# A change to a kernel

A Trainium2 kernel in raw Bass. Each change is traced through the code before it is run; then its result is given, and at the end why.

## The inputs

From the reference program:

~~~python
kernel_name = 'mk_adj_preln_d2_adj_r2_4ba3f4'
_drawn_inputs = setup_inputs
def setup_inputs(seed: int=0):
    np.random.seed(seed)
    _w = jnp.asarray
    def _rec_inputs():
        import jax
        import jax.numpy as jnp
        _gk = jax.random.key(seed)
        x = -0.0005207 + 1.001 * jax.random.normal(jax.random.fold_in(_gk, 1), (4096, 128), jnp.float32)
        _a = jax.random.bernoulli(jax.random.fold_in(_gk, 2), 0.000488281, (4096, 4096))
        adj = _a.astype(jnp.int32)
        return (x, adj)
    x, adj = _rec_inputs()
    def _L0_gnn_setup():
        import jax, jax.numpy as jnp
        import numpy as np
        N, IN_DIM, OUT_DIM = (4096, 128, 128)
        NEG_INF = -1000000000.0
        key = jax.random.key(seed)
        k1, k2, k3, k4 = jax.random.split(key, 4)
        X = jax.random.normal(k1, (N, IN_DIM), dtype=jnp.float32)
        A = jax.random.randint(k2, (N, N), 0, 2).astype(jnp.int32)
        W_fc = jax.random.normal(k3, (IN_DIM, OUT_DIM), dtype=jnp.float32) * (1.0 / np.sqrt(IN_DIM))
        b_fc = jnp.zeros((OUT_DIM,), dtype=jnp.float32)
        w_att = jax.random.normal(k4, (2 * OUT_DIM,), dtype=jnp.float32) * (1.0 / np.sqrt(2 * OUT_DIM))
        b_att = jnp.zeros((), dtype=jnp.float32)
        return {'X': X, 'A': A, 'W_fc': W_fc, 'b_fc': b_fc, 'w_att': w_att, 'b_att': b_att}
    _L0_gnn_all = _L0_gnn_setup()
    _L0_gnn_in = {k: v for k, v in _L0_gnn_all.items() if k in ('W_fc', 'b_fc', 'w_att', 'b_att')}
    del _L0_gnn_all
    def _L1_gnn_setup():
        import jax, jax.numpy as jnp
        import numpy as np
        NUM_HEADS = 4
        ALPHA = 0.2
        NEG_INF = -9000000000000000.0
        LN_EPS = 1e-05
        key = jax.random.key(seed)
        k_x, k_adj, k_W, k_a, k_g, k_b = jax.random.split(key, 6)
        N, Fin, Fout = (2048, 128, 128)
        head_dim = Fout // NUM_HEADS
        x = jax.random.normal(k_x, (N, Fin), dtype=jnp.float32)
        adj = jax.random.randint(k_adj, (N, N), 0, 2, dtype=jnp.int32)
        lim_W = 1.414 * np.sqrt(6.0 / (Fin + Fout))
        W = jax.random.uniform(k_W, (Fin, Fout), jnp.float32, -lim_W, lim_W)
        lim_a = 1.414 * np.sqrt(6.0 / (2 * head_dim + 1))
        a = jax.random.uniform(k_a, (2 * head_dim, 1), jnp.float32, -lim_a, lim_a)
        gamma = jax.random.normal(k_g, (Fout,), dtype=jnp.float32) * 0.1 + 1.0
        beta = jax.random.normal(k_b, (Fout,), dtype=jnp.float32) * 0.1
        return {'x': x, 'adj': adj, 'W': W, 'a': a, 'gamma': gamma, 'beta': beta}
    _L1_gnn_all = _L1_gnn_setup()
    _L1_gnn_in = {k: v for k, v in _L1_gnn_all.items() if k in ('W', 'a', 'gamma', 'beta')}
    del _L1_gnn_all
    return {'x': x, 'adj': adj, 'L0_gnn_W_fc': _L0_gnn_in['W_fc'], 'L0_gnn_b_fc': _L0_gnn_in['b_fc'], 'L0_gnn_w_att': _L0_gnn_in['w_att'], 'L0_gnn_b_att': _L0_gnn_in['b_att'], 'L1_gnn_W': _L1_gnn_in['W'], 'L1_gnn_a': _L1_gnn_in['a'], 'L1_gnn_gamma': _L1_gnn_in['gamma'], 'L1_gnn_beta': _L1_gnn_in['beta']}
def setup_inputs(seed=0):
    import zlib
    import numpy as np
    out = dict(_drawn_inputs(seed))
    spreads = {'L0_gnn_b_fc': (0.0, 0.1)}
    factors = {}
    for name, (base, spread) in spreads.items():
        noise = np.random.default_rng([zlib.crc32(name.encode()), seed]).standard_normal(out[name].shape)
        drawn = base * np.exp(spread * noise) if base else spread * noise
        out[name] = jnp.asarray(drawn.astype(out[name].dtype))
    for name, factor in factors.items():
        out[name] = (out[name] * factor).astype(out[name].dtype)
    return out
~~~

## The kernel

This version passes the check below. Parts that the changes do not touch are left out, as marked.

~~~python
import concourse.bass as bass
from concourse import mybir
from contextlib import ExitStack
def gnn_two_layers(nc, x, adj, w_fc, b_fc, w_att, b_att, w1, a1, gamma, beta, out):
    f32 = mybir.dt.float32
    bf16 = mybir.dt.bfloat16
    f16 = mybir.dt.float16
    f8 = mybir.dt.float8e4
    i32 = mybir.dt.int32
    u32 = mybir.dt.uint32
    u16 = mybir.dt.uint16
    i8 = mybir.dt.int8
# ... lines 13 to 15 left out
    AX = mybir.AxisListType.X
    N, D = x.shape
    P = 128
    NB = N // P
    NT = NB // 2
    HEADS = 4
    DH = D // HEADS
    C0 = D + 1
    W0 = 3 * C0 + 1
    C1 = DH + 1
    W1 = 3 * C1
    E0, E1 = D + 2, D + 2 * HEADS
    HALF = N // 2
# ... lines 29 to 32 left out
    BANK = 512
# ... lines 34 to 36 left out
    x1_dram = nc.dram_tensor("x1_rows", (P, NT, 2 * D), f32, kind="Internal").ap()
    si_dram = nc.dram_tensor("si_rows", (HEADS * NB, P), f32, kind="Internal").ap()
    ctx = ExitStack()
    with ctx:
        def sb(name, shape, dt):
            return ctx.enter_context(nc.sbuf_tensor(name, shape, dt))
        def sem(name):
            return ctx.enter_context(nc.semaphore(name))
# ... lines 45 to 61 left out
        hx = sb("hx", [P, NB, E1], f32)
        arena_a = sb("arena_a", [P, 40960], u8)
        stage = [part(arena_a, q * 8192, [HALF], i32) for q in range(4)]
        mask = [part(arena_a, 32768 + q * 2048, [HALF], u8) for q in range(2)]
# ... lines 66 to 75 left out
        v0_parts = v0[:, :, 0:3 * C0].rearrange("p j (c s) -> p j c s", s=3)
        xin = part(arena_b, 0, [NB, D], f32)
# ... lines 78 to 81 left out
        raw0 = part(arena_b, 18432, [NB, 6], f32)
# ... lines 83 to 90 left out
        xb = part(arena_c, 0, [2, 2, D], f32)
        tmp = part(arena_c, 0, [GB, C1], f32)
        arena_d = sb("arena_d", [P, 2 * E0 * 4], u8)
        wx0 = part(arena_d, 0, [E0], f32)
        bias0 = part(arena_d, E0 * 4, [E0], f32)
        ac = part(arena_d, 0, [HEADS, 2, NB], f32)
        ident = sb("ident", [P, P], f32)
        ident_h = sb("ident_h", [P, P], f16)
        ones = sb("ones", [P, P], f32)
        wx1 = sb("wx1", [P, E1], f32)
        hsum0 = sb("hsum0", [P, D], f32)
# ... lines 102 to 104 left out
        agg = sb("agg", [P, 2, C0], f32)
        cent = sb("cent", [P, 2, D], f32)
        hT = sb("hT", [P, 2, D], f32)
        stats = sb("stats", [P, 2, 6], f32)
        mv = sb("mv", [P, NB, 2], f32)
        std = sb("std", [P, NB], f32)
        rstd = sb("rstd", [P, NB], f32)
        bd = sb("bd", [P, HEADS, NB, 2], f32)
        nsj = sb("nsj", [P, HEADS, NB], f32)
        lone = sb("lone", [P, NB], f32)
        fac = sb("fac", [P, NB], f32)
        wj = sb("wj", [P, NB], f32)
        small = sb("small", [P, 16], f32)
        eps = sb("eps", [P, 1], f32)
        max_neg = sb("max_neg", [P, 1], f32)
# ... lines 120 to 125 stand in the diff
        siT = hT[:, 1, :]
        den = hT[:, 1, :].rearrange("p (h b) -> p h b", b=NB)
        si_flat = agg[:, :, :].rearrange("p k c -> p (k c)")[:, 0:HEADS * NB]
        ps = ctx.enter_context(nc.psum_tensor("ps", [P, 8 * BANK], f32))
        ps_words = [ps[:, k * BANK:(k + 1) * BANK].bitcast(f16) for k in range(2)]
        ps_l0 = [[ps[:, (2 + 2 * u + k) * BANK:(2 + 2 * u + k) * BANK + W0] for k in range(2)]
                 for u in range(2)]
        ps_l0_pair = [ps[:, (2 + 2 * u) * BANK:(4 + 2 * u) * BANK].rearrange("p (k c) -> p k c", k=2)
# ... lines 134 to 139 stand in the diff
        w_in = sem("w_in")
        wa1_zero = sem("wa1_zero")
        zeros = sem("zeros")
        consts = sem("consts")
        adj_in = [sem(f"adj_in{q}") for q in range(4)]
        xb_in = [sem(f"xb_in{u}") for u in range(2)]
        x1_stored = [sem(f"x1_stored{u}") for u in range(2)]
        stats_made = sem("stats_made")
# ... lines 148 to 155 left out
        h0_made = sem("h0_made")
        hsum_done = sem("hsum_done")
        hsum_read = sem("hsum_read")
# ... lines 159 to 165 left out
        wj_made = sem("wj_made")
        one_made = sem("one_made")
# ... lines 168 to 173 stand in the diff
        l0_done = sem("l0_done")
        l0_read = sem("l0_read")
        epi = sem("epi")
        x1_made = sem("x1_made")
        mv_made = sem("mv_made")
        std_made = sem("std_made")
        rstd_made = sem("rstd_made")
        cent_made = sem("cent_made")
        cent_T = sem("cent_T")
        hT_made = sem("hT_made")
        proj_done = sem("proj_done")
        h1_made = sem("h1_made")
# ... lines 186 to 195 left out
        hsum1_done = sem("hsum1_done")
# ... lines 197 to 202 left out
        pv_done = sem("pv_done")
# ... lines 204 to 211 left out
        o_stats = sem("o_stats")
# ... lines 213 to 220 left out
        o_made = sem("o_made")
        o_out = [sem(f"o_out{k}") for k in range(2)]
# ... lines 223 to 228 stand in the diff
        OG = 4
# ... lines 230 to 235 stand in the diff
        o_raw = part(arena_a, 8704, [NB, 6], f32)
        def flat(ap):
            return ap.rearrange("p a c -> p (a c)")
        def row(t3, b, cols=None):
            v = t3[:, bass.ds(b, 1), :] if cols is None else t3[:, bass.ds(b, 1), cols]
            return flat(v)
        def wait_value(eng, signal, value):
            eng.wait_ge(signal, value).then_inc(waits_passed, 1)
        def mean_variance(dve, raw, done):
# ... lines 245 to 248 left out
            nc.vector.tensor_tensor(mv[:, :, 1], raw[:, :, 2], raw[:, :, 5], ALU.add).then_inc(done, 1)
            dve.wait_ge(done, 3)
            nc.vector.tensor_scalar(mv[:, :, 0], total, 0.5, None, ALU.mult).then_inc(done, 1)
            nc.vector.tensor_tensor(gap2, gap, gap, ALU.mult).then_inc(done, 1)
            nc.vector.tensor_scalar(mv[:, :, 1], mv[:, :, 1], 1.0 / D, None, ALU.mult).then_inc(done, 1)
            dve.wait_ge(done, 6)
            nc.vector.scalar_tensor_tensor(out=mv[:, :, 1], in0=gap2, scalar=0.25, in1=mv[:, :, 1],
                                           op0=ALU.mult, op1=ALU.add).then_inc(done, 1)
        block = ctx.enter_context(nc.Block())
# ... lines 258 to 288 stand in the diff
            si_v = si_dram.rearrange("(h g b) m -> h g (b m)", h=HEADS, g=2)
            def rows(h, g):
                sp.dma_start(srow[g], si_v[h, g].partition_broadcast(P)).then_inc(srow_in[g], 16)
            rows(0, 0)
            rows(0, 1)
            with sp.Fori(1, HEADS) as h:
                for g in range(2):
                    wait_value(sp, cmp_act, h * (2 * NU) + (g + 1 - 2) * NU)
# ... lines 297 to 316 left out
        def _(pool):
            nc.gpsimd.memset(wa1, 0.0).then_inc(wa1_zero, 1)
            nc.gpsimd.memset(ident[:, :], 0.0).then_inc(zeros, 1)
            nc.gpsimd.memset(ident_h[:, :], 0.0).then_inc(zeros, 1)
            nc.gpsimd.memset(ones[:, :], 1.0).then_inc(consts, 1)
            nc.gpsimd.memset(eps[:, :], EPS).then_inc(consts, 1)
            nc.gpsimd.memset(hsum1[:, :, DH:C1], float(N)).then_inc(head_out, 2)
            pool.wait_ge(zeros, 2)
# ... lines 325 to 330 stand in the diff
                prod = prod_pool.rearrange("p j b c -> p (j b) c")
                base = h * (NCH * V1_LINKS) + c * V1_LINKS
                def link(ins, k):
                    ins.then_inc(v1_chain, 1)
                    wait_value(pool, v1_chain, base + k)
                if not isinstance(h, int) or c > 0:
                    wait_value(pool, v1_made, h * NCH + c)
                bd_h = bd[:, bass.ds(h, 1), js, :].rearrange("p a j b -> p (a j) b")
                nc.gpsimd.tensor_copy(prod_pool[:, :, :, DH], bd_h)
                for b in range(2):
                    last = nc.gpsimd.tensor_tensor(prod_pool[:, :, b, 0:DH], hx[:, js, bass.ds(h * DH, DH)],
# ... lines 342 to 352 left out
                def link(ins, k):
                    ins.then_inc(fin_chain, 1)
                    wait_value(pool, fin_chain, (h * 2 + g) * FIN + k)
# ... lines 356 to 388 left out
        def _(act):
# ... lines 390 to 401 left out
                    act.dma_start(wa1[h * DH:(h + 1) * DH, k * HEADS + h:k * HEADS + h + 1],
                                  a1[k * DH:(k + 1) * DH, :]).then_inc(w_in, 16)
# ... lines 404 to 424 stand in the diff
                        adj_word[:, (q % 2) * (NT // 2):(q % 2 + 1) * (NT // 2),
# ... lines 426 to 456 stand in the diff
            for k, t_k in enumerate((t_b, t_c)):
                nc.scalar.activation(ac[:, :, k, :], t_k, ACT.Exp).then_inc(exps_made, 1)
            act.wait_ge(si_T, 1)
            nc.scalar.activation(siT, ps[:, 2 * BANK:2 * BANK + P], ACT.Copy).then_inc(siT_made, 1)
            with act.Fori(0, HEADS) as h:
                for g in range(2):
                    wait_value(act, srow_in[g], h * 16 + 16)
                    with act.Fori(0, NU // 2) as jj:
                        for k in range(2):
                            act.wait_ge(q_made, h * (2 * NU) + g * NU + jj * 2 + k + 1)
                            for p in range(k + 1):
                                last = nc.scalar.activation(
# ... lines 469 to 474 left out
            for n in range(NOG):
# ... lines 476 to 478 left out
                for b in range(OG):
                    B = n * OG + b
                    last = nc.scalar.activation(o_y_buf[k][:, b, :], hx[:, B, 0:D], ACT.Identity,
                                                scale=rstd[:, B:B + 1], bias=o_bias[:, B:B + 1])
                last.then_inc(o_norm, 1)
# ... lines 484 to 491 stand in the diff
            dve.wait_ge(consts, 4)
            nc.vector.tensor_scalar(bcol_wide, ones[:, :], bcol, None, ALU.mult).then_inc(bcol_made, 1)
            dve.wait_ge(w_T, 1)
            nc.vector.tensor_copy(wt, ps_t).then_inc(wt_made, 1)
            dve.wait_ge(wx_done, 1)
            at = 7 * BANK
            nc.vector.tensor_copy(wx0[:, D:E0], ps[:, at:at + 2])
            nc.vector.tensor_copy(wx1[:, D:E1], ps[:, at + 2:at + 2 + 2 * HEADS])
            nc.vector.tensor_copy(bias0[:, :], ps[:, at + 16:at + 16 + E0]).then_inc(wx_made, 1)
            dve.wait_ge(std0_made, 1)
            nc.vector.reciprocal(rstd[:, :], std[:, :]).then_inc(rstd0_made, 1)
            dve.wait_ge(rstd0_made, 1)
            dve.wait_ge(wx_made, 1)
            def center(t):
                for k in range(2):
                    last = nc.vector.tensor_scalar(row(xin, t * 2 + k), row(xin, t * 2 + k),
# ... lines 508 to 525 stand in the diff
            dve.wait_ge(max_row, 1)
            nc.vector.reduce_max(small[0:1, 2:3], ps[0:1, 6 * BANK:6 * BANK + P], AX).then_inc(max_one, 1)
            dve.wait_ge(max_all, 1)
            nc.vector.tensor_scalar(max_neg[:, :], ps[:, 7 * BANK:7 * BANK + 1], -1.0, None, ALU.mult)\
# ... lines 530 to 532 left out
            nc.vector.tensor_scalar(std[:, :], fac[:, :], max_neg[:, :], None, ALU.subtract)\
                .then_inc(fac_steps, 1)
            dve.wait_ge(fac_steps, 2)
# ... lines 536 to 634 stand in the diff
            nc.vector.reduce_max(max4[:, :], sj, AX).then_inc(tr_max, 1)
            nc.vector.tensor_copy(si_flat.rearrange("p (h j) -> p h j", j=NB), si).then_inc(si_flat_made, 1)
            nc.vector.tensor_scalar(nsj[:, :, :], sj, -1.0, None, ALU.mult).then_inc(q_made, 2)
            dve.wait_ge(q_made, 2)
            dve.wait_ge(tr_pe, 1)
            nc.vector.reduce_max(small[0:HEADS, 0:1], ps[0:HEADS, 6 * BANK:6 * BANK + P], AX)\
# ... lines 641 to 663 left out
            with dve.Fori(0, HEADS) as h:
                for g in range(2):
# ... lines 666 to 684 left out
                    for n in range(BANKS):
# ... lines 686 to 689 left out
                        nc.vector.tensor_reduce(
                            res[g][:, 2 * n:2 * n + 2].rearrange("p a b c -> p (a b c)"),
                            ps_acc[:, n, 0:4 * W1].rearrange("p (c s) -> p c s", s=3), AX, ALU.add)\
                            .then_inc(bank_read, 1)
            dve.wait_ge(head_out, 2 * HEADS + 2)
            nc.vector.reciprocal(den, den).then_inc(o_rden, 1)
            dve.wait_ge(o_rden, 1)
            for h in range(HEADS):
                cols = hx[:, :, h * DH:(h + 1) * DH]
                last = nc.vector.tensor_tensor(cols, cols, den[:, h, :].unsqueeze(2)
# ... lines 700 to 707 stand in the diff
            nc.vector.reciprocal(rstd[:, :], std[:, :]).then_inc(o_rstd, 1)
            dve.wait_ge(o_rstd, 1)
            nc.vector.scalar_tensor_tensor(out=o_bias, in0=mv[:, :, 0], scalar=-1.0, in1=rstd[:, :],
                                           op0=ALU.mult, op1=ALU.mult).then_inc(o_bias_made, 1)
# ... lines 712 to 721 left out
        def _(pe):
            pe.wait_ge(w_in, 16 * (8 + 2 * HEADS))
            pe.wait_ge(consts, 4)
            for k, w in enumerate((wx0, wx1)):
                last = nc.tensor.transpose(ps_t[:, k, :], w[:, 0:D], ident[:, :])
            last.then_inc(w_T, 1)
            pe.wait_ge(wt_made, 1)
            pe.wait_ge(bcol_made, 1)
            at = 7 * BANK
            for o, n, lhsT, rhs in ((0, 2, wt[:, 0, :], wa0), (2, 2 * HEADS, wt[:, 1, :], wa1),
# ... lines 732 to 772 stand in the diff
                    pe.wait_ge(packed, n + 1)
                    if n >= 2:
                        pe.wait_ge(adj_kept, n - 1)
                    for a in range(NT // 2):
                        last = nc.tensor.transpose(ps_words[hf][:, a * P:(a + 1) * P],
                                                   words[hf][:, a * P:(a + 1) * P], ident_h[:, :])
                    last.then_inc(transposed, 1)
            def aggregate(B):
                s = B // 2
                pe.wait_ge(adj_kept, 2 * B + 2)
# ... lines 783 to 810 stand in the diff
                             start=True, stop=True).then_inc(tr_pe, 1)
            pe.wait_ge(si_flat_made, 1)
            nc.tensor.transpose(ps[:, 2 * BANK:2 * BANK + P], si_flat, ident[:, :]).then_inc(si_T, 1)
# ... lines 814 to 823 stand in the diff
                    for jt in range(NU):
                        k = jt % 2
                        if g == 0 and jt % (CH // 2) == 0:
                            wait_value(pe, v1_made, h * NCH + jt // (CH // 2) + 1)
# ... lines 828 to 871 left out
~~~

## The check

Each version is built for the chip and then run in the instruction-level simulator with its race detector on. The run must end, and the outputs must be finite and agree with the reference within bounds. A version can fail by a data race, a semaphore race, a deadlock, NaN or inf, wrong values, a read of memory that it has not written, or a refusal by the build. The simulator fills memory that was never written with NaN and refuses most reads of bytes that still belong to an earlier tile.

## Change 1, to the kernel above

~~~diff
--- before.py
+++ after.py
@@ -120,6 +120,7 @@
         max4 = sb("max4", [P, HEADS], f32)
         diag4 = sb("diag4", [HEADS, HEADS], f32)
         batt = sb("batt", [P, 1], f32)
+        colsum = bd[:, :, :, :].rearrange("p h j k -> p (h j k)")[:, 0:D]
         t_a = cent[:, 0, :].rearrange("p (h b) -> p h b", b=NB)
         t_b = cent[:, 1, :].rearrange("p (h b) -> p h b", b=NB)
         t_c = hT[:, 0, :].rearrange("p (h b) -> p h b", b=NB)
@@ -134,6 +135,9 @@
                       for u in range(2)]
         ps_t = ps[:, 6 * BANK:6 * BANK + 2 * D].rearrange("p (k c) -> p k c", k=2)
         ps_p = ps[:, 7 * BANK:7 * BANK + 2 * E1].rearrange("p (k c) -> p k c", k=2)
+        ps_t2 = [ps_t, ps[:, 4 * BANK:4 * BANK + 2 * D].rearrange("p (k c) -> p k c", k=2)]
+        ps_p2 = [ps_p, ps[:, 5 * BANK:5 * BANK + 2 * E1].rearrange("p (k c) -> p k c", k=2)]
+        hT2 = [hT[:, :, :], cent[:, :, :]]
         ps_acc = ps[:, :].rearrange("p (b c) -> p b c", c=BANK)
         waits_passed = sem("waits_passed")
         x_in = sem("x_in")
@@ -168,6 +172,9 @@
         v0_rest = sem("v0_rest")
         v0_cast = sem("v0_cast")
         masked = sem("masked")
+        masked_pool = sem("masked_pool")
+        colsum_steps = sem("colsum_steps")
+        v0_scaled = sem("v0_scaled")
         packed = sem("packed")
         transposed = sem("transposed")
         adj_kept = sem("adj_kept")
@@ -223,6 +230,8 @@
         NU = NT
         BANKS = 8
         EPI = 7
+        POOL_Q = (0,)
+        DVE_Q = tuple(q for q in range(4) if q not in POOL_Q)
         V1_LINKS = 6
         CH = 4
         NCH = NB // CH
@@ -230,6 +239,8 @@
         NOG = NB // OG
         V0_STEPS = [(c, s) for k in range(NCH + 2) for s in range(3) for c in [k - s] if 0 <= c < NCH]
         V0_COUNT = {cs: n + 1 for n, cs in enumerate(V0_STEPS)}
+        V0_RESTS = [cs for cs in V0_STEPS if cs[1] > 0]
+        V0_REST_COUNT = {cs: n + 1 for n, cs in enumerate(V0_RESTS)}
         o_x1_buf = [part(arena_a, k * 2048, [OG, D], f32) for k in range(2)]
         o_y_buf = [part(arena_a, 4096 + k * 2048, [OG, D], f32) for k in range(2)]
         o_bias = part(arena_a, 8192, [NB], f32)
@@ -258,31 +269,38 @@
         @block.sync
         def _(sp):
             sp.dma_start(xin.rearrange("p (t q) d -> p t (q d)", q=2), x_v).then_inc(x_in, 16)
-            def body(t, u, has0, has1, has2, half):
-                if has0:
-                    for q in range(4):
+            def masks_read(t, q):
+                if q in POOL_Q:
+                    sp.wait_ge(masked_pool, t * len(POOL_Q) + POOL_Q.index(q) + 1 - len(POOL_Q))
+                else:
+                    at = DVE_Q.index(q)
+                    sp.wait_ge(masked, t * len(DVE_Q) + at + 1 - len(DVE_Q))
+            def body(t, u, has0, has1, has3, half):
+                v = 1 - u
+                for q in range(4):
+                    if has0:
                         if not isinstance(t, int) or t > 0:
-                            sp.wait_ge(masked, t * 4 + q - 3)
+                            masks_read(t, q)
                         sp.dma_start(stage[q], adj_v[t, q // 2][:, (q % 2) * HALF:(q % 2 + 1) * HALF])\
                           .then_inc(adj_in[q], 16)
+                    if q == 1 and has3:
+                        sp.wait_ge(x1_made, t - 2)
+                        sp.dma_start(x1_dram[:, t - 3], flat(xb[:, v])).then_inc(x1_stored[v], 16)
                 if has1:
-                    v = 1 - u
-                    if not isinstance(t, int) or t > 2:
+                    if has3:
                         wait_value(sp, x1_stored[v], (half if u else half - 1) * 16)
                         sp.wait_ge(cent_made, t + NT - 2)
                     sp.dma_start(flat(xb[:, v]), x_v[:, t - 1]).then_inc(xb_in[v], 16)
-                if has2:
-                    sp.wait_ge(x1_made, t - 1)
-                    sp.dma_start(x1_dram[:, t - 2], flat(xb[:, u])).then_inc(x1_stored[u], 16)
             body(0, 0, True, False, False, 0)
             body(1, 1, True, True, False, 0)
-            body(2, 0, True, True, True, 1)
+            body(2, 0, True, True, False, 1)
             body(3, 1, True, True, True, 1)
             with sp.Fori(2, NT // 2) as half:
                 body(half * 2, 0, True, True, True, half)
                 body(half * 2 + 1, 1, True, True, True, half)
             body(NT, 0, False, True, True, NT // 2)
             body(NT + 1, 1, False, False, True, NT // 2)
+            body(NT + 2, 0, False, False, True, NT // 2 + 1)
             sp.wait_ge(siT_made, 1)
             sp.dma_start(si_dram, siT).then_inc(si_out, 16)
             sp.wait_ge(si_out, 16)
@@ -325,6 +343,45 @@
             for m in (ident, ident_h):
                 nc.gpsimd.affine_select(out=m[:, :], in_=m[:, :], compare_op=ALU.not_equal, fill=1.0,
                                         base=0, pattern=[[-1, P]], channel_multiplier=1).then_inc(consts, 1)
+            def add_to_colsum(B, k):
+                nc.gpsimd.tensor_tensor(colsum[:, :], colsum[:, :], row(hx, B, slice(0, D)), ALU.add)\
+                    .then_inc(colsum_steps, 1)
+                wait_value(pool, colsum_steps, k)
+            def compare(t):
+                for n, q in enumerate(POOL_Q):
+                    if not isinstance(t, int) or 4 * t + q >= 2:
+                        wait_value(pool, packed, t * 4 + q - 1)
+                    wait_value(pool, adj_in[q], t * 16 + 16)
+                    nc.gpsimd.tensor_scalar(mask[q % 2], stage[q], 1.0, 0.0, ALU.min, ALU.max)\
+                        .then_inc(masked_pool, 1)
+            compare(0)
+            nc.gpsimd.memset(colsum[:, :], 0.0).then_inc(colsum_steps, 1)
+            pool.wait_ge(colsum_steps, 1)
+            for t in range(NT):
+                pool.wait_ge(h0_made, t + 1)
+                for k in range(2):
+                    add_to_colsum(2 * t + k, 2 * t + k + 2)
+            pool.wait_ge(one_made, 2)
+            pool.wait_ge(wj_made, 1)
+            for c in range(NCH):
+                js = slice(c * CH, (c + 1) * CH)
+                nc.gpsimd.tensor_tensor(hx[:, js, 0:C0], hx[:, js, 0:C0],
+                                        wj[:, js].unsqueeze(2).to_broadcast([P, CH, C0]), ALU.mult)\
+                    .then_inc(v0_scaled, 1)
+            pool.wait_ge(hsum_done, 1)
+            nc.gpsimd.memset(colsum[:, :], 0.0).then_inc(colsum_steps, 1)
+            pool.wait_ge(colsum_steps, NB + 2)
+            def sums(s):
+                wait_value(pool, h1_made, s * 2 + 2)
+                for k in range(2):
+                    add_to_colsum(s * 2 + k, s * 2 + (k + NB + 3))
+            for t in range(1, 4):
+                compare(t)
+            with pool.Fori(4, NT) as t:
+                compare(t)
+                sums(t - 4)
+            for t in range(NT, NT + 4):
+                sums(t - 4)
             def build(h, c):
                 js = slice(c * CH, (c + 1) * CH)
                 dst = v1[:, js].rearrange("p j b (c s) -> p (j b) c s", s=3)
@@ -404,21 +461,28 @@
             act.wait_ge(aggr_made, 7)
             act.wait_ge(consts, 4)
             nc.scalar.activation(std[:, :], mv[:, :, 1], ACT.Sqrt, bias=eps[:, :]).then_inc(std0_made, 1)
-            act.wait_ge(cent_T, 1)
-            nc.scalar.activation(hT[:, :, :], ps_t, ACT.Copy).then_inc(hT_made, 1)
-            with act.Fori(1, NT) as t:
+            def copy_turned(t, u, free):
                 act.wait_ge(cent_T, t + 1)
-                act.wait_ge(proj_done, t)
-                nc.scalar.activation(hT[:, :, :], ps_t, ACT.Copy).then_inc(hT_made, 1)
+                if free:
+                    act.wait_ge(proj_done, t - 1)
+                nc.scalar.activation(hT2[u], ps_t2[u], ACT.Copy).then_inc(hT_made, 1)
+            copy_turned(0, 0, False)
+            copy_turned(1, 1, False)
+            with act.Fori(1, NT // 2) as tt:
+                copy_turned(tt * 2, 0, True)
+                copy_turned(tt * 2 + 1, 1, True)
             act.wait_ge(neg_made, 1)
             nc.scalar.activation(wj[:, :], hx[:, :, D + 1], ACT.Exp, bias=max_neg[:, :]).then_inc(wj_made, 1)
             act.wait_ge(fac_made, 1)
             nc.scalar.activation(fac[:, :], fac[:, :], ACT.Exp).then_inc(wj_made, 1)
             for c, s in V0_STEPS:
                 js = slice(c * CH, (c + 1) * CH)
-                act.wait_ge(v0_rest, V0_COUNT[c, s])
+                if s == 0:
+                    act.wait_ge(v0_scaled, c + 1)
+                else:
+                    act.wait_ge(v0_rest, V0_REST_COUNT[c, s])
                 nc.scalar.activation(v0_parts[:, js, :, s], hx[:, js, 0:C0], ACT.Copy).then_inc(v0_cast, 1)
-            def body(t, has0, has1, has2):
+            def body(t, u, has0, has3):
                 def keep(q):
                     act.wait_ge(transposed, t * 4 + q + 1)
                     nc.scalar.activation(
@@ -426,31 +490,37 @@
                                  bass.ds(t * (2 * P) + (q // 2) * P, P)],
                         ps_words[q % 2].rearrange("p (a m) -> p a m", m=P), ACT.Copy,
                         scale=float(ONE)).then_inc(adj_kept, 1)
+                v = 1 - u
+                if has3:
+                    act.wait_ge(mv_made, t - 2)
+                    nc.scalar.activation(std[:, 0:2], mv[:, 0:2, 1], ACT.Sqrt, bias=eps[:, :])\
+                        .then_inc(std_made, 1)
                 if has0:
                     keep(0)
                     keep(1)
-                if has2:
-                    act.wait_ge(cent_T, t + NT - 1)
+                if has3:
+                    act.wait_ge(cent_T, t + (NT - 2))
                     nc.scalar.activation(hT[:, :, :], ps_t, ACT.Copy).then_inc(hT_made, 1)
-                    act.wait_ge(proj_done, t + NT - 1)
-                    act.wait_ge(rstd_made, t - 1)
-                    for k in range(2):
-                        nc.scalar.activation(row(hx, t * 2 - 4 + k), ps_p[:, k, :], ACT.Copy,
-                                             scale=rstd[:, k:k + 1]).then_inc(h1_made, 1)
                 if has0:
                     keep(2)
                     keep(3)
-                if has1:
-                    act.wait_ge(mv_made, t)
-                    nc.scalar.activation(std[:, 0:2], mv[:, 0:2, 1], ACT.Sqrt, bias=eps[:, :])\
-                        .then_inc(std_made, 1)
-            body(0, True, False, False)
-            body(1, True, True, False)
-            with act.Fori(2, NT) as t:
-                body(t, True, True, True)
-            body(NT, False, True, True)
-            body(NT + 1, False, False, True)
+                if has3:
+                    act.wait_ge(proj_done, t + (NT - 2))
+                    act.wait_ge(rstd_made, t - 2)
+                    for k in range(2):
+                        nc.scalar.activation(row(hx, t * 2 + (k - 6)), ps_p[:, k, :], ACT.Copy,
+                                             scale=rstd[:, 2 * v + k:2 * v + k + 1]).then_inc(h1_made, 1)
+            body(0, 0, True, False)
+            body(1, 1, True, False)
+            body(2, 0, True, False)
+            body(3, 1, True, True)
+            with act.Fori(2, NT // 2) as half:
+                body(half * 2, 0, True, True)
+                body(half * 2 + 1, 1, True, True)
+            for t in range(NT, NT + 3):
+                body(t, t % 2, False, True)
             act.wait_ge(bexp_in, 1)
+            act.wait_ge(hsum1_done, 1)
             for k, slope in enumerate((1.0, SLOPE)):
                 nc.scalar.activation(bd[:, :, :, k], t_a, ACT.Exp, scale=slope).then_inc(exps_made, 1)
             act.wait_ge(aexp_in, 2)
@@ -484,8 +554,8 @@
         @block.vector
         def _(dve):
             dve.wait_ge(x_in, 16)
-            with dve.Fori(0, NB) as b:
-                nc.vector.bn_stats(row(raw0, b), row(xin, b)).then_inc(stats_made, 1)
+            for b in range(NB):
+                nc.vector.bn_stats(raw0[:, b, :], xin[:, b, :]).then_inc(stats_made, 1)
             dve.wait_ge(stats_made, NB)
             mean_variance(dve, raw0, aggr_made)
             dve.wait_ge(w_in, 16 * (8 + 2 * HEADS))
@@ -508,18 +578,21 @@
                                                    row(mv, t * 2 + k, slice(0, 1)), 0.0,
                                                    ALU.subtract, ALU.max)
                 last.then_inc(cent_made, 1)
-            def scaled(t):
+            def scaled(t, u):
                 dve.wait_ge(proj_done, t + 1)
                 for k in range(2):
                     last = nc.vector.scalar_tensor_tensor(
-                        out=row(hx, t * 2 + k, slice(0, E0)), in0=ps_p[:, k, 0:E0],
+                        out=row(hx, t * 2 + k, slice(0, E0)), in0=ps_p2[u][:, k, 0:E0],
                         scalar=rstd[:, bass.ds(t * 2 + k, 1)], in1=bias0[:, :], op0=ALU.mult, op1=ALU.add)
                 last.then_inc(h0_made, 1)
-            center(0)
-            with dve.Fori(1, NT) as t:
+            for t in range(4):
                 center(t)
-                scaled(t - 1)
-            scaled(NT - 1)
+            with dve.Fori(2, NT // 2) as tt:
+                for u in range(2):
+                    center(tt * 2 + u)
+                    scaled(tt * 2 + (u - 4), u)
+            for t in range(NT - 4, NT):
+                scaled(t, t % 2)
             dve.wait_ge(h0_made, NT)
             nc.vector.reduce_max(small[:, 0:1], hx[:, :, D + 1], AX).then_inc(max_part, 1)
             nc.vector.tensor_scalar(fac[:, :], hx[:, :, D], batt[:, :], None, ALU.add).then_inc(fac_steps, 1)
@@ -536,99 +609,140 @@
             nc.vector.scalar_tensor_tensor(out=fac[:, :], in0=fac[:, :], scalar=max_neg[:, :],
                                            in1=std[:, :], op0=ALU.subtract, op1=ALU.subtract)\
                 .then_inc(fac_made, 1)
-            dve.wait_ge(hsum_done, 1)
-            nc.vector.tensor_copy(hsum0[:, :], ps[:, 5 * BANK:5 * BANK + D]).then_inc(hsum_read, 1)
             nc.vector.memset(hx[:, :, D:C0], 1.0).then_inc(one_made, 1)
             nc.vector.memset(v0[:, :, W0 - 1:W0], 1.0).then_inc(one_made, 1)
-            dve.wait_ge(one_made, 2)
-            dve.wait_ge(wj_made, 1)
-            for c, s in V0_STEPS:
+            dve.wait_ge(hsum_done, 1)
+            nc.vector.tensor_copy(hsum0[:, :], ps[:, 3 * BANK:3 * BANK + D]).then_inc(hsum_read, 1)
+            for c, s in V0_RESTS:
                 js = slice(c * CH, (c + 1) * CH)
-                if s == 0:
-                    nc.vector.tensor_tensor(hx[:, js, 0:C0], hx[:, js, 0:C0],
-                                            wj[:, js].unsqueeze(2).to_broadcast([P, CH, C0]), ALU.mult)\
-                        .then_inc(v0_rest, 1)
-                else:
-                    dve.wait_ge(v0_cast, V0_COUNT[c, s - 1])
-                    nc.vector.tensor_tensor(hx[:, js, 0:C0], hx[:, js, 0:C0], v0_parts[:, js, :, s - 1],
-                                            ALU.subtract).then_inc(v0_rest, 1)
+                dve.wait_ge(v0_cast, V0_COUNT[c, s - 1])
+                nc.vector.tensor_tensor(hx[:, js, 0:C0], hx[:, js, 0:C0], v0_parts[:, js, :, s - 1],
+                                        ALU.subtract).then_inc(v0_rest, 1)
             dve.wait_ge(wj_made, 2)
-            def take(t):
+            def take(t, u, has0, has2, has3, half):
+                s, v = t - 2, 1 - u
                 def compare(q):
+                    if not has0:
+                        return
                     if not isinstance(t, int) or 4 * t + q >= 2:
                         dve.wait_ge(packed, t * 4 + q - 1)
                     dve.wait_ge(adj_in[q], t * 16 + 16)
                     nc.vector.tensor_scalar(mask[q % 2], stage[q], 0.0, None, ALU.is_gt).then_inc(masked, 1)
                 def pack(q):
-                    dve.wait_ge(masked, t * 4 + q + 1)
+                    if not has0:
+                        return
+                    if q in POOL_Q:
+                        dve.wait_ge(masked_pool, t * len(POOL_Q) + POOL_Q.index(q) + 1)
+                    else:
+                        dve.wait_ge(masked, t * len(DVE_Q) + DVE_Q.index(q) + 1)
                     if not isinstance(t, int) or 4 * t + q >= 2:
                         dve.wait_ge(transposed, t * 4 + q - 1)
                     pair = mask[q % 2].rearrange("p (w b) -> p w b", b=2)
                     nc.vector.scalar_tensor_tensor(out=words[q % 2], in0=pair[:, :, 1], scalar=256.0,
                                                    in1=pair[:, :, 0], op0=ALU.mult, op1=ALU.add)\
                         .then_inc(packed, 1)
-                for q in (0, 2):
-                    compare(q)
-                    compare(q + 1)
-                    pack(q)
-                    pack(q + 1)
-            def epilogue(s, v, half):
-                def link(ins, k):
-                    ins.then_inc(epi, 1)
-                    dve.wait_ge(epi, s * EPI + k)
-                later = not isinstance(s, int) or s > 0
-                two = bass.ds(s * 2, 2)
-                dve.wait_ge(l0_done, s * 2 + 2)
-                link(nc.vector.tensor_reduce(
-                    agg[:, :, :], ps_l0_pair[v][:, :, 0:3 * C0].rearrange("p k (c s) -> p k c s", s=3),
-                    AX, ALU.add), 1)
-                nc.vector.tensor_scalar(lone[:, two], ps_l0_pair[v][:, :, W0 - 1], 0.0, None, ALU.is_equal)\
-                    .then_inc(l0_read, 1)
-                link(nc.vector.tensor_tensor(small[:, 0:2], agg[:, :, D], fac[:, two], ALU.mult), 2)
-                dve.wait_ge(l0_read, s + 1)
-                link(nc.vector.scalar_tensor_tensor(out=small[:, 2:4], in0=lone[:, two], scalar=float(N),
-                                                    in1=small[:, 0:2], op0=ALU.mult, op1=ALU.add), 3)
-                link(nc.vector.reciprocal(small[:, 4:6], small[:, 2:4]), 4)
-                nc.vector.tensor_tensor(small[:, 6:8], fac[:, two], small[:, 4:6], ALU.mult)
-                link(nc.vector.tensor_tensor(small[:, 8:10], lone[:, two], small[:, 4:6], ALU.mult), 5)
-                dve.wait_ge(xb_in[v], half * 16 + 16)
-                for k in range(2):
-                    last = nc.vector.scalar_tensor_tensor(
-                        out=xb[:, v, k, :], in0=agg[:, k, 0:D], scalar=small[:, 6 + k:7 + k],
-                        in1=xb[:, v, k, :], op0=ALU.mult, op1=ALU.add)
-                link(last, 6)
-                for k in range(2):
-                    last = nc.vector.scalar_tensor_tensor(
-                        out=xb[:, v, k, :], in0=hsum0[:, :], scalar=small[:, 8 + k:9 + k],
-                        in1=xb[:, v, k, :], op0=ALU.mult, op1=ALU.add)
-                last.then_inc(x1_made, 1)
-                dve.wait_ge(x1_made, s + 1)
-                for k in range(2):
-                    last = nc.vector.bn_stats(stats[:, k, :], xb[:, v, k, :])
-                last.then_inc(epi, 1)
-                wait_value(dve, epi, s * EPI + 7)
-                for k in range(2):
-                    last = nc.vector.bn_aggr(mv[:, k, :], stats[:, k, :])
-                last.then_inc(mv_made, 1)
-                dve.wait_ge(std_made, s + 1)
-                if later:
-                    dve.wait_ge(h1_made, s * 2)
-                nc.vector.reciprocal(rstd[:, 0:2], std[:, 0:2]).then_inc(rstd_made, 1)
-                if later:
-                    dve.wait_ge(cent_T, s + NT)
-                for k in range(2):
-                    last = nc.vector.tensor_scalar(cent[:, k, :], xb[:, v, k, :], mv[:, k, 0:1], 0.0,
-                                                   ALU.subtract, ALU.max)
-                last.then_inc(cent_made, 1)
-            take(0)
-            take(1)
-            epilogue(0, 0, 0)
-            with dve.Fori(1, NT // 2) as half:
-                take(half * 2)
-                epilogue(half * 2 - 1, 1, half - 1)
-                take(half * 2 + 1)
-                epilogue(half * 2, 0, half)
-            epilogue(NT - 1, 1, NT // 2 - 1)
+                two = bass.ds(t * 2 - 4, 2)
+                def made(k):
+                    dve.wait_ge(epi, t * EPI + (k - 2 * EPI))
+                def step_sum():
+                    dve.wait_ge(l0_done, t * 2 - 2)
+                    nc.vector.tensor_reduce(
+                        agg[:, :, :], ps_l0_pair[u][:, :, 0:3 * C0].rearrange("p k (c s) -> p k c s", s=3),
+                        AX, ALU.add).then_inc(epi, 1)
+                    nc.vector.tensor_scalar(lone[:, two], ps_l0_pair[u][:, :, W0 - 1], 0.0, None, ALU.is_equal)\
+                        .then_inc(l0_read, 1)
+                def step_weight():
+                    made(1)
+                    nc.vector.tensor_tensor(small[:, 0:2], agg[:, :, D], fac[:, two], ALU.mult).then_inc(epi, 1)
+                def step_count():
+                    made(2)
+                    dve.wait_ge(l0_read, t - 1)
+                    nc.vector.scalar_tensor_tensor(out=small[:, 2:4], in0=lone[:, two], scalar=float(N),
+                                                   in1=small[:, 0:2], op0=ALU.mult, op1=ALU.add)\
+                        .then_inc(epi, 1)
+                def step_reciprocal():
+                    made(3)
+                    nc.vector.reciprocal(small[:, 4:6], small[:, 2:4]).then_inc(epi, 1)
+                def step_factors():
+                    made(4)
+                    nc.vector.tensor_tensor(small[:, 6:8], fac[:, two], small[:, 4:6], ALU.mult)
+                    nc.vector.tensor_tensor(small[:, 8:10], lone[:, two], small[:, 4:6], ALU.mult)\
+                        .then_inc(epi, 1)
+                def step_rows():
+                    made(5)
+                    dve.wait_ge(xb_in[u], half * 16)
+                    for k in range(2):
+                        last = nc.vector.scalar_tensor_tensor(
+                            out=xb[:, u, k, :], in0=agg[:, k, 0:D], scalar=small[:, 6 + k:7 + k],
+                            in1=xb[:, u, k, :], op0=ALU.mult, op1=ALU.add)
+                    last.then_inc(epi, 1)
+                def step_lone_rows():
+                    made(6)
+                    for k in range(2):
+                        last = nc.vector.scalar_tensor_tensor(
+                            out=xb[:, u, k, :], in0=hsum0[:, :], scalar=small[:, 8 + k:9 + k],
+                            in1=xb[:, u, k, :], op0=ALU.mult, op1=ALU.add)
+                    last.then_inc(x1_made, 1)
+                def step_statistics():
+                    dve.wait_ge(x1_made, t - 1)
+                    for k in range(2):
+                        last = nc.vector.bn_stats(stats[:, k, :], xb[:, u, k, :])
+                    last.then_inc(epi, 1)
+                    wait_value(dve, epi, t * EPI + (7 - 2 * EPI))
+                    for k in range(2):
+                        last = nc.vector.bn_aggr(mv[:, k, :], stats[:, k, :])
+                    last.then_inc(mv_made, 1)
+                def center_rstd():
+                    dve.wait_ge(std_made, t - 2)
+                    if not isinstance(t, int) or t > 4:
+                        dve.wait_ge(h1_made, t * 2 - 8)
+                    nc.vector.reciprocal(rstd[:, 2 * v:2 * v + 2], std[:, 0:2]).then_inc(rstd_made, 1)
+                def center_rows():
+                    if not isinstance(t, int) or t > 3:
+                        dve.wait_ge(cent_T, t + (NT - 3))
+                    for k in range(2):
+                        last = nc.vector.tensor_scalar(cent[:, k, :], xb[:, v, k, :], mv[:, k, 0:1], 0.0,
+                                                       ALU.subtract, ALU.max)
+                    last.then_inc(cent_made, 1)
+                for q in (0, 1):
+                    if q in DVE_Q:
+                        compare(q)
+                if has3:
+                    center_rows()
+                    center_rstd()
+                pack(0)
+                if has2:
+                    step_sum()
+                pack(1)
+                if has2:
+                    step_weight()
+                    if 2 not in DVE_Q:
+                        step_count()
+                if 2 in DVE_Q:
+                    compare(2)
+                    if has2:
+                        step_count()
+                compare(3)
+                if has2:
+                    step_reciprocal()
+                    step_factors()
+                pack(2)
+                if has2:
+                    step_rows()
+                pack(3)
+                if has2:
+                    step_lone_rows()
+                    step_statistics()
+            take(0, 0, True, False, False, 0)
+            take(1, 1, True, False, False, 0)
+            take(2, 0, True, True, False, 1)
+            take(3, 1, True, True, True, 1)
+            with dve.Fori(2, NT // 2) as half:
+                take(half * 2, 0, True, True, True, half)
+                take(half * 2 + 1, 1, True, True, True, half)
+            take(NT, 0, False, True, True, NT // 2)
+            take(NT + 1, 1, False, True, True, NT // 2)
+            take(NT + 2, 0, False, False, True, NT // 2 + 1)
             dve.wait_ge(h1_made, 2 * NT)
             si = hx[:, :, D:D + HEADS].rearrange("p j h -> p h j")
             sj = hx[:, :, D + HEADS:E1].rearrange("p j h -> p h j")
@@ -700,8 +814,8 @@
                                                .to_broadcast([P, NB, DH]), ALU.mult)
             last.then_inc(o_scaled, 1)
             dve.wait_ge(o_scaled, 1)
-            with dve.Fori(0, NB) as b:
-                nc.vector.bn_stats(row(o_raw, b), row(hx, b, slice(0, D))).then_inc(o_stats, 1)
+            for b in range(NB):
+                nc.vector.bn_stats(o_raw[:, b, :], hx[:, b, 0:D]).then_inc(o_stats, 1)
             dve.wait_ge(o_stats, NB)
             mean_variance(dve, o_raw, o_aggr)
             dve.wait_ge(o_std, 1)
@@ -732,41 +846,38 @@
                                     (16, D, bcol_wide, ident[:, :]), (16 + D, 2, bcol_wide, wa0)):
                 last = nc.tensor.matmul(ps[:, at + o:at + o + n], lhsT, rhs, start=True, stop=True)
             last.then_inc(wx_done, 1)
-            def flip(t, rows_of, free):
+            def flip(t, u, rows_of, read):
                 pe.wait_ge(cent_made, t + 1)
-                if free:
-                    pe.wait_ge(hT_made, t)
+                if read > 0:
+                    pe.wait_ge(hT_made, read)
                 for k in range(2):
-                    last = nc.tensor.transpose(ps_t[:, k, :], rows_of(k), ident[:, :])
+                    last = nc.tensor.transpose(ps_t2[u][:, k, :], rows_of(k), ident[:, :])
                 last.then_inc(cent_T, 1)
-            def project(t, w, cols):
+            def project(t, u, w, cols):
                 pe.wait_ge(hT_made, t + 1)
                 for k in range(2):
-                    last = nc.tensor.matmul(ps_p[:, k, 0:cols], hT[:, k, :], w[:, 0:cols], start=True, stop=True)
+                    last = nc.tensor.matmul(ps_p2[u][:, k, 0:cols], hT2[u][:, k, :], w[:, 0:cols],
+                                            start=True, stop=True)
                 last.then_inc(proj_done, 1)
-            def column_sums(B):
-                return nc.tensor.matmul(ps[:, 5 * BANK:5 * BANK + D], ones[:, :], hx[:, B, 0:D],
-                                        start=(B == 0), stop=(B == NB - 1))
+            def column_sums(bank, done):
+                nc.tensor.matmul(ps[:, bank * BANK:bank * BANK + D], ones[:, :], colsum[:, :],
+                                 start=True, stop=True).then_inc(done, 1)
             pe.wait_ge(wx_made, 1)
-            flip(0, lambda k: xin[:, k, :], False)
-            for t in range(NT):
-                if t + 1 < NT:
-                    flip(t + 1, lambda k: xin[:, 2 * (t + 1) + k, :], True)
-                if t:
-                    pe.wait_ge(h0_made, t)
-                project(t, wx0, E0)
-                if t:
-                    column_sums(2 * t - 2)
-                    column_sums(2 * t - 1)
-            pe.wait_ge(h0_made, NT)
-            column_sums(NB - 2)
-            column_sums(NB - 1).then_inc(hsum_done, 1)
+            for t in range(NT + 1):
+                if t < NT:
+                    flip(t, t % 2, lambda k: xin[:, 2 * t + k, :], t - 1)
+                if t > 0:
+                    if t > 2:
+                        pe.wait_ge(h0_made, t - 2)
+                    project(t - 1, (t - 1) % 2, wx0, E0)
             pe.wait_ge(max_part, 1)
             nc.tensor.matmul(ps[0:1, 6 * BANK:6 * BANK + P], small[:, 0:1], ident[:, :],
                              start=True, stop=True).then_inc(max_row, 1)
             pe.wait_ge(max_one, 1)
             nc.tensor.matmul(ps[:, 7 * BANK:7 * BANK + 1], ones[0:1, :], small[0:1, 2:3],
                              start=True, stop=True).then_inc(max_all, 1)
+            pe.wait_ge(colsum_steps, NB + 1)
+            column_sums(3, hsum_done)
             def turn(B):
                 for hf in range(2):
                     n = 2 * B + hf
@@ -783,28 +894,31 @@
                 if B % 2 == 0 and s >= 2:
                     pe.wait_ge(l0_read, s - 1)
                 for J in range(NB):
+                    if B == 0 and J % CH == 0:
+                        pe.wait_ge(v0_cast, V0_COUNT[J // CH, 2])
                     last = nc.tensor.matmul(ps_l0[s % 2][B % 2], adj_f8[:, J // 2, B * P:(B + 1) * P, J % 2],
                                             v0[:, J, :], start=(J == 0), stop=(J == NB - 1))
                 last.then_inc(l0_done, 1)
-            for t in range(NT + 2):
+            for t in range(NT + 3):
+                s = t - 3
                 if t < NT:
                     turn(2 * t)
+                if s >= 0:
+                    flip(NT + s, 0, lambda k: cent[:, k, :], NT + s)
+                if 1 <= t <= NT:
+                    aggregate(2 * t - 1)
+                if t < NT:
+                    turn(2 * t + 1)
+                if s >= 0:
+                    if s >= 1:
+                        pe.wait_ge(h1_made, 2 * s)
+                    else:
+                        pe.wait_ge(h0_made, NT)
+                    project(NT + s, 0, wx1, E1)
                 if t == 0:
-                    pe.wait_ge(v0_cast, 3 * NCH)
                     pe.wait_ge(one_made, 2)
                     pe.wait_ge(hsum_read, 1)
-                if t >= 2:
-                    flip(NT + t - 2, lambda k: cent[:, k, :], True)
-                if 1 <= t <= NT:
-                    aggregate(2 * t - 1)
-                if t >= 2:
-                    if t >= 3:
-                        pe.wait_ge(h1_made, 2 * t - 4)
-                    else:
-                        pe.wait_ge(h0_made, NT)
-                    project(NT + t - 2, wx1, E1)
                 if t < NT:
-                    turn(2 * t + 1)
                     aggregate(2 * t)
             pe.wait_ge(tr_max, 1)
             nc.tensor.matmul(ps[0:HEADS, 6 * BANK:6 * BANK + P], max4[:, :], ident[:, :],
@@ -814,10 +928,10 @@
             pe.wait_ge(tr_diag, 1)
             nc.tensor.matmul(ps[:, 7 * BANK:7 * BANK + HEADS], ones[0:HEADS, :], diag4[:, :],
                              start=True, stop=True).then_inc(tr_pe, 1)
-            column_sums(0).then_inc(pv_done, 2)
-            for B in range(1, NB):
-                last = column_sums(B)
-            last.then_inc(hsum1_done, 1)
+            pe.wait_ge(colsum_steps, 2 * NB + 2)
+            nc.tensor.matmul(ps[:, 5 * BANK:5 * BANK + D], ones[:, :], colsum[:, :],
+                             start=True, stop=True).then_inc(pv_done, 2)
+            column_sums(5, hsum1_done)
             pe.wait_ge(siT_made, 1)
             with pe.Fori(0, HEADS) as h:
                 for g in range(2):
~~~

### Trace

1. Hunks in order.
- `colsum` is a view of `bd` (4·32·2 = 256 floats, first 128). `ps_t2` is banks 6 and 4, `ps_p2` banks 7 and 5, `hT2` is hT and cent.
- New semaphores: `masked_pool`, `colsum_steps`, `v0_scaled`. New constants: `POOL_Q=(0,)`, `DVE_Q=(1,2,3)`, `V0_RESTS`, `V0_REST_COUNT`.
- Sync: `masks_read`, x1 store moved to t-3.
- Pool: compare(q=0), column sums, v0 scaling.
- Act: paired `copy_turned`, body at lag 3.
- Vector: unrolled bn_stats, center lead of 4, `take` with interleaved epilogue.
- PE: flip/project over two slots, column sums from `colsum`, layer loop at lag 3.

2. Layer-0 prologue, PE. For t: flip(t, t%2, read=t-1), then project(t-1). flip(2) waits `hT_made >= 1`: ACT has read bank 6 of t=0. flip(3) waits 2, bank 4 read. The new flip(t) overwrites the slot of t-2, needing hT_made t-1. Correct. project(t-1) for t>2 waits `h0_made >= t-2`: project index p=t-1 overwrites the p-2 slot, needing h0_made p-1 = t-2. Correct. ACT copy_turned(t) waits proj_done t-1: project(t-2) has read hT2[u]. Correct. In layer 0 banks 4 and 5 are otherwise `ps_l0[1]`, not yet in use.

3. DVE in the prologue. center(0..3), then center(4), scaled(0,u=0), center(5), scaled(1,u=1); tt=2 gives tt*2+(0-4)=0 and 4+(1-4)=1. Last tt=7: scaled(10), scaled(11); the tail is 12..15. `center` writes xin in place, no hazard. Does center's target wait on anything? scaled(t) writes hx, read only by pool. Is rstd of 32 columns fixed there? Yes. mean `mv` likewise.

4. Does cent, now hT2[1], clash with other prologue users? `t_a`, `t_b` on cent are late. First `center_rows` at take(3) writes cent; project(15) reading cent finished: scaled(15) waited proj_done 16. That closes it. hT written at ACT body(3) waits cent_T t+14=17; project(14) is done by then.

5. Pool colsum. memset increments colsum_steps to 1. add k = 2t+k+2: first add reaches 2, and the wait is for 2. Last 33 = NB+1. PE waits 33, then column_sums(3). bank 3 is free (ps_l0[0][1]) until aggregate. hsum_done → DVE reads bank 3 → hsum_read → PE waits before aggregate(0), which writes bank 2. Fine. Pool waits hsum_done, memset → 34 = NB+2, wait 34. Layer 1: s*2+k+35; s=0,k=0: 35. Last s=15,k=1: 30+1+35=66=2NB+2. PE waits 66. Good. Does anything else touch `bd` meanwhile? Its first other write is ACT exps, behind hsum1_done. Omitted Pool lines later read bd in build; these come after.

6. `compare(0)` on Pool runs first: 4*0+0>=2 false; waits adj_in[0] 16, then writes mask[0] and reads stage[0]. Arena_a holds only stage/mask here? stage 0 at 0..8191, mask at 32768. hx and xin are elsewhere. Before the change DVE compare happened after the prologue, but the DMA into stage[0] already ran at the start, so stage is not shared. mask[0] at 32768..34815 may be aliased by views in omitted lines 66-75; they are not visible. Operands: int32 in, u8 out, `ALU.min 1.0, ALU.max 0.0` on 0/1 gives 0/1. GpSimd arithmetic in fp32 is legal.

7. Pool order against h0: Pool waits in h0_made 1..16. Then one_made 2: DVE memset hx[:, :, D:C0] (column 128 only). Does that race with Pool's `add_to_colsum`, reading columns 0:D? Disjoint columns 0..127. With `fac` reading hx column D: same DVE queue, earlier fac_steps waited. `reduce_max` reads D+1. ACT wj reads column D+1=129, C0=129 so Pool's scaling covers 0..128. Disjoint. Good.

8. Pool scaling in hx: waits one_made 2 and wj_made 1. `hx` column sums read by Pool itself, completed via waits. wj read fine. `wj_made >= 1`: two ACT increments in order on the same queue. v0_scaled counts 1..8; ACT waits c+1 for s==0. Pool cores share partitions, in place. Four-way: DVE rest(c,1) waits v0_cast of (c,0), after the ACT read of scaled data. Transitive from Pool. V0_RESTS order: DVE issue order equals filtered steps; count matches ACT's V0_REST_COUNT. ACT (c,s) waits rest of (c,s), DVE waits cast (c,s-1), earlier in V0_STEPS. No cycle.

9. DVE order: one_made memsets, then wait hsum_done, which needs colsum_steps 33. Of DVE's signals Pool needs h0_made 16 only. PE needs max_part and max_one before column_sums; DVE does those earlier. No cycle. v0 memset of last column: v0 aliases arena_b (xin, raw0?) maybe. Formerly memset followed hsum_done; now precedes it. v0 over xin: xin last read by PE flips, finished by h0_made 16. Closed by `dve.wait_ge(h0_made, NT)`. ACT v0_parts writes follow the same.

10. Pool `compare(t)` loop: t=1 waits packed 3 (t*4+0-1): pack index 2 (t=0,q=2) the last reader of mask[0]. DVE take(0): compare(1); pack(0) waits masked_pool 1; pack(1) waits masked 1; compare(2) waits packed 1; compare(3) waits packed 2; pack(2) waits masked 2, transposed 1; pack(3) masked 3, transposed 2. Mask[0]: q=0 Pool, q=2 DVE, WAW ordered by packed. DVE compare(2) follows pack(0), which waited masked_pool. Good. compare(1) at t: packed 4t.

11. Pool sums(t-4) in the loop: t=4: compare(4) waits packed 15 and adj_in[0] 80, then sums(0) waits h1_made 2. h1 for s=0 is made by ACT body(3). Does compare(5) for DVE take(5) depend on Pool sums(0)? s=0 needs take(3)/ACT body(3). Fine: lag. At t=NT sums(12..15). ACT body(18) makes 15. `wait_value` for k=0 needs h1_made 2s+2. hx block s written by ACT, was its layer-0 content read? ACT's v0 casts are covered: PE waited for v0_cast in aggregate(0), before the projection whose proj_done ACT waits for; DVE rest subtractions precede the ACT cast that waits v0_rest. Good; Pool scaling too.

12. Masks_read in sync: q=0 at t waits masked_pool t+0+1-1 = t: Pool has read stage[0] for t-1. q=1: masked 3t+0-2: t=1 → 1. q=3: 3t. Good. x_in etc. At t≥3 with q==1: waits x1_made t-2: made in take(t-1) step s=t-3. Sync is at DMAs for t; DVE take(t-1) needs adj_in(t-1), already issued. Then q=2,3 DMA of t after it; DVE take(t) needs them later. x1_stored wait: t=3,u=1,v=0: just stored xb[0] x1_stored[0] value: half=1 → 16. First store on v=0 → 16. t=4,u=0,v=1: store xb[1] for s=1; wait half-1=1 →16. t=5: half=2 → 32. Good. cent_made t+NT-2: t=3 → 17: layer-1 center s=0, done in take(3), reading xb[0]. Then DMA of x(t-1=2) into xb[0]. DVE take(4) step_rows waits xb_in[0] half*16=32: loads for t=1 (x0) 16, t=3 (x2) 32. Good. take(2): half 1 → 16. take(3), u=1: xb_in[1] 16, load at body(2). Body(3) blocks on cent_made 17 in take(3), needing std_made 1 only for rstd; center_rows needs mv only. Is mv wait present? `center_rows` of s=t-3 reads mv made in take(t-1): bn_aggr on the same queue, no mv_made wait by DVE.

13. Is that stale? take(3): order is compare(1), center_rows, center_rstd. mv written at the end of take(2) `step_statistics`, followed by compare(1) as one DVE instruction. The old code had `dve.wait_ge(std_made, s+1)` before cent, which ordered mv through ACT. Now center_rows precedes center_rstd's std_made wait. The scalar `mv[:, k, 0:1]` is read with only compare(1)'s waits between: packed 4t, adj_in[1]. packed t*4 at q=1: `packed >= 4t`, the increment of pack(3) of t-1. pack(3) is issued before step_lone_rows, so it says nothing about bn_aggr. In the tail take(16) compare returns at once, so nothing lies between bn_aggr and center_rows except waits on cent_T (19-... t+13=29), which concerns the previous s=12 flip.

14. Does another semaphore close it? cent_T for s=t-4 depends on center s-1, earlier than bn_aggr. cent_made not. The Trainium skill states that a same-engine read-after-write on DVE with no semaphore is read stale for a [P,1] scalar operand, though one intervening DVE op removes that in measurement. Whether the race detector demands a semaphore within DVE: the code itself waits on `aggr_made`-like chains, `made(k)` and `x1_made` for every same-queue RAW, e.g. `dve.wait_ge(x1_made, t - 1)` before bn_stats. Elsewhere an unwaited same-queue RAW needs checking: pack(1)... waits masked. `fac` and `one_made` followed by waits. bn_stats → `wait_value(dve, epi, ...)`. rstd after std from ACT. So the passing code leaves no short same-engine RAW unguarded, and mv is the first.

15. xb[v] read in center_rows: x1_made waited. small and agg reuse: step_sum of t overwrites agg after step_rows t-1, whose completion was waited by made(6). WAR on mv: bn_aggr(t) after center_rows, with made(1), a wait on a later DVE increment, between them, and ACT sqrt reads mv: bn_aggr t writes while ACT reads mv of t-3: center_rstd waited std_made. Fine. std WAR: ACT writes std for s+1 after mv_made; mv_made s+1 comes after center_rstd's reciprocal in issue order. rstd[2v] reuse: h1_made t*2-8: t=5 → 2, s=0. Good.

16. Counts: EPI increments per s: sum, weight, count, reciprocal, factors, rows, statistics = 7. OK. ACT cent_T t+14 at t=3 → 17 good; PE flip(16) read 16. flip(17) waits hT_made 17. PE project at t=3 h0_made; t=4 h1_made 2. ACT body(3) keep(0) before hT copy, PE turn(6) first: consistent. Aggregation of `l0_read >= s-1` covers banks reuse; lone follows tensor_reduce. Bank 4/5 used from aggregate(2) on, after h0_made 16 via hsum.

17. Forecast: certain on every schedule, the mv write by bn_aggr and the mv scalar read in center_rows on the Vector queue have no semaphore between them. The first meeting is take(3). This should be reported as a data race; deadlock and value faults were not found.

Verdict before the run: it fails with a data race (chance of passing: 14 in 100).

### Result

The version failed with a data race.

~~~text
RaceCondition: Single-core race (core 0)
READ(mv) without proper synchronization with prior op WRITE(mv) which is DVE instruction #169, but this READ is only synchronized with DVE instructions through #168.
Prior Instruction I-1964 : DVE BNStatsAggregate out=[dt.float32@mv_set:[[64, 128], [1, 2]]] in=[dt.float32@stats_set:[[12, 128], [1, 6]]] 
Current Instruction I-1969 : DVE TensorScalarPtr out=[dt.float32@cent_set:[[256, 128], [1, 128]]] in=[dt.float32@arena_c_set:[[528, 128], [1, 128]], dt.float32@mv_set:[[64, 128], [1, 1]], 0] op0=AluOpType.subtract reverse0=False op1=AluOpType.max reverse1=False apply_transpose=False is_tensor_scalar_addr=False is_scalar_tensor_tensor=False is_tensor_tensor_scan=False negate_second_output=False 
~~~

## Trying a fix

Step 13 found it. The message's WRITE(mv), DVE #169, is the `BNStatsAggregate` of `step_statistics`; its READ is the `TensorScalarPtr` of `center_rows` with `mv[:, k, 0:1]` as scalar. Only #168 is synchronized, so `center_rows` has to wait for `mv_made` at `t - 2`.

~~~diff
--- before.py
+++ after.py
@@ -699,4 +699,5 @@
                     nc.vector.reciprocal(rstd[:, 2 * v:2 * v + 2], std[:, 0:2]).then_inc(rstd_made, 1)
                 def center_rows():
+                    dve.wait_ge(mv_made, t - 2)
                     if not isinstance(t, int) or t > 3:
                         dve.wait_ge(cent_T, t + (NT - 3))
~~~

For block `t - 3`, `mv_made` reaches `t - 2` when its second `bn_aggr` completes: 1 at `t = 3`, 16 at `t = 18`. That increment is issued in the previous `take`, so the wait cannot deadlock, and the next one comes after the wait on the same queue. One added line changes no count or memory. The risk is a later fault that this early stop hid, perhaps among the new Pool work or in left-out lines. Chance of passing: 82 in 100.

The patched version passed the check.

The run confirms that the missing wait was the only fault the check finds; the patched version was not run on a chip. The patch cures the race. It keeps the centering ahead of the `std_made` wait and gives up only the freedom to start it before `bn_aggr` completes. By the printed waits, calling `center_rstd()` before `center_rows()` would also do; that version was not run. "Only #168 is synchronized" is too narrow: the message says "through #168", so earlier DVE instructions are covered too.

## Why change 1 failed

The rule, in the message and in the Trainium skill's VectorE page, is that issue order on the Vector queue does not make a read-after-write safe. In the passing kernel `dve.wait_ge(std_made, s + 1)` stood before the centering, and ACT raised `std_made` only after `act.wait_ge(mv_made, t)`.

That page measured staleness between consecutive operations and none with one operation between. Here at least one always lies between, so harm on a chip is unclear and not run.

The trace in hindsight. The forecast was right, by the real cause. Step 13 decided it, and step 14 tied it to the rule on Vector scalars.

Step 13 is right that in take(16) only waits lie between the pair of `bn_aggr` and `center_rows`. Counted for each k there, one operation still lies between write and read: for k = 0 the second `bn_aggr`, for k = 1 the first centering instruction.

Two remarks are false as written, though neither bears on the fault. Step 3 says that only Pool reads `hx`; the Vector engine reads its columns D and D + 1 for `fac` and `reduce_max`, and ACT reads it too, as step 7 partly lists. Step 8 says that the Pool cores share partitions; in these instructions each core works on its own 16.

Step 6 left possible aliases of `mask[0]` open, and step 9 guessed where `v0` lies ("maybe"), both on left-out lines. The patched version passes with only the wait added, so the simulator finds no fault from either; likewise for the counts in steps 10 to 12 and 16.

To carry over. When a software-pipelined epilogue is reordered on the Vector engine, list the waits that stood before each moved read, including those that covered its producer through another engine, and check that an explicit drain stands between producer and read or that some remaining wait before the read can be met only after that producer has completed. It may count the producer's own increment, that of a later compute operation on its queue, or, like `std_made`, that of another engine which itself waited for the producer.
